# Final layernorm of the expert loop: the normalising step moves from GpSimd to the Vector engine, one trip late, with its semaphores recounted

A Trainium2 kernel in raw Bass, reviewed for correctness before it was run.

## The reference

~~~python
import numpy as np
import jax
import jax.numpy as jnp
def _softmax(x, axis=-1):
    return jax.nn.softmax(x, axis=axis)
def _gelu(x):
    return jax.nn.gelu(x, approximate=True)
def _silu(x):
    return jax.nn.silu(x)
def _sigmoid(x):
    return jax.nn.sigmoid(x)
def _layernorm(x, axis=-1, eps=1e-05):
    m = jnp.mean(x, axis=axis, keepdims=True)
    v = jnp.var(x, axis=axis, keepdims=True)
    return (x - m) / jnp.sqrt(v + eps)
def _scatter_add(tgt, idx, src, axis=0):
    return tgt.at[idx].add(src)
def _segment_sum(src, seg, n):
    return jax.ops.segment_sum(src, seg, n)
kernel_name = 'mk_seq_postln_d1_jaxref_r8_0e5d3e'
def setup_inputs(seed: int=0):
    np.random.seed(seed)
    _w = jnp.asarray
    def _L0_attn_setup():
        import jax, jax.numpy as jnp
        import numpy as np
        D_MODEL = 128
        N_HEADS = 16
        LATENT_HEADS = 8
        LATENT_DIM = 64
        N_LATENTS = 64
        WINDOW = 32
        HEAD_DIM = D_MODEL // N_HEADS
        LAT_HD = LATENT_DIM // LATENT_HEADS
        B, S = (2, 512)
        def _pool_to_latents(x):
            Bx, Sx, C = x.shape
            chunk = max(1, Sx // N_LATENTS)
            return x.reshape(Bx, N_LATENTS, chunk, C).mean(axis=2)
        def _local_window_attn(Q, K, V):
            Bx, H, Sx, D = Q.shape
            W = WINDOW
            nb = Sx // W
            Qb = Q.reshape(Bx, H, nb, W, D)
            Kp = jnp.pad(K, ((0, 0), (0, 0), (W, 0), (0, 0))).reshape(Bx, H, nb + 1, W, D)
            Vp = jnp.pad(V, ((0, 0), (0, 0), (W, 0), (0, 0))).reshape(Bx, H, nb + 1, W, D)
            Kw = jnp.concatenate([Kp[:, :, :-1], Kp[:, :, 1:]], axis=3)
            Vw = jnp.concatenate([Vp[:, :, :-1], Vp[:, :, 1:]], axis=3)
            i = jnp.arange(W)[:, None]
            j = jnp.arange(2 * W)[None, :]
            base = (j > i) & (j <= i + W)
            blk0 = (jnp.arange(nb) > 0)[:, None, None] | (j >= W)[None, :, :]
            mask = base[None, :, :] & blk0
            sc = jnp.einsum('bhnid,bhnjd->bhnij', Qb, Kw) / np.sqrt(D).astype(np.float32)
            sc = jnp.where(mask[None, None], sc, -jnp.inf)
            p = jax.nn.softmax(sc, axis=-1)
            out = jnp.einsum('bhnij,bhnjd->bhnid', p, Vw)
            return out.reshape(Bx, H, Sx, D)
        key = jax.random.key(seed)
        ks = jax.random.split(key, 11)
        std = 0.02
        w = lambda k, shp: jax.random.normal(k, shp, jnp.float32) * std
        return {'x': jax.random.normal(ks[0], (B, S, D_MODEL), jnp.float32), 'wq': w(ks[1], (D_MODEL, D_MODEL)), 'wk': w(ks[2], (D_MODEL, D_MODEL)), 'wv': w(ks[3], (D_MODEL, D_MODEL)), 'wgq': w(ks[4], (D_MODEL, LATENT_DIM)), 'wgk': w(ks[5], (D_MODEL, LATENT_DIM)), 'wgv': w(ks[6], (D_MODEL, LATENT_DIM)), 'r_out_w': w(ks[7], (LATENT_DIM, D_MODEL)), 'gate_local_w': w(ks[8], (N_HEADS, HEAD_DIM)), 'gate_remote_w': w(ks[9], (N_HEADS, HEAD_DIM)), 'w_out': w(ks[10], (D_MODEL, D_MODEL))}
    _L0_attn_in = _L0_attn_setup()
    def _L0_ffn_setup():
        import jax, jax.numpy as jnp
        import numpy as np
        HIDDEN = 128
        NUM_EXPERTS = 8
        TOP_K = 2
        B, S = (2, 256)
        key = jax.random.key(seed)
        k1, k2, k3, k4, k5 = jax.random.split(key, 5)
        d, dff, E = (HIDDEN, 4 * HIDDEN, NUM_EXPERTS)
        x = jax.random.normal(k1, (B, S, d), dtype=jnp.float32)
        W1 = jax.random.normal(k2, (E, d, dff), dtype=jnp.float32) * (1.0 / np.sqrt(d))
        b1 = jax.random.normal(k3, (E, dff), dtype=jnp.float32) * 0.01
        W2 = jax.random.normal(k4, (E, dff, d), dtype=jnp.float32) * (1.0 / np.sqrt(dff))
        b2 = jax.random.normal(k5, (E, d), dtype=jnp.float32) * 0.01
        return {'x': x, 'W1': W1, 'b1': b1, 'W2': W2, 'b2': b2}
    _L0_ffn_in = _L0_ffn_setup()
    _d = {'L0_attn_x': _L0_attn_in['x'], 'L0_attn_wq': _L0_attn_in['wq'], 'L0_attn_wk': _L0_attn_in['wk'], 'L0_attn_wv': _L0_attn_in['wv'], 'L0_attn_wgq': _L0_attn_in['wgq'], 'L0_attn_wgk': _L0_attn_in['wgk'], 'L0_attn_wgv': _L0_attn_in['wgv'], 'L0_attn_r_out_w': _L0_attn_in['r_out_w'], 'L0_attn_gate_local_w': _L0_attn_in['gate_local_w'], 'L0_attn_gate_remote_w': _L0_attn_in['gate_remote_w'], 'L0_attn_w_out': _L0_attn_in['w_out'], 'L0_ffn_W1': _L0_ffn_in['W1'], 'L0_ffn_b1': _L0_ffn_in['b1'], 'L0_ffn_W2': _L0_ffn_in['W2'], 'L0_ffn_b2': _L0_ffn_in['b2']}
    _x0 = _d['L0_attn_x']
    _d['L0_attn_x'] = jax.random.normal(jax.random.fold_in(jax.random.key(seed), 1), (4, 512, 128), dtype=_x0.dtype)
    del _x0
    return _d
def reference(L0_attn_x, L0_attn_wq, L0_attn_wk, L0_attn_wv, L0_attn_wgq, L0_attn_wgk, L0_attn_wgv, L0_attn_r_out_w, L0_attn_gate_local_w, L0_attn_gate_remote_w, L0_attn_w_out, L0_ffn_W1, L0_ffn_b1, L0_ffn_W2, L0_ffn_b2):
    def _L0_attn_ref(x, wq, wk, wv, wgq, wgk, wgv, r_out_w, gate_local_w, gate_remote_w, w_out):
        import jax, jax.numpy as jnp
        import numpy as np
        D_MODEL = 128
        N_HEADS = 16
        LATENT_HEADS = 8
        LATENT_DIM = 64
        N_LATENTS = 64
        WINDOW = 32
        HEAD_DIM = D_MODEL // N_HEADS
        LAT_HD = LATENT_DIM // LATENT_HEADS
        B, S = (2, 512)
        def _pool_to_latents(x):
            Bx, Sx, C = x.shape
            chunk = max(1, Sx // N_LATENTS)
            return x.reshape(Bx, N_LATENTS, chunk, C).mean(axis=2)
        def _local_window_attn(Q, K, V):
            Bx, H, Sx, D = Q.shape
            W = WINDOW
            nb = Sx // W
            Qb = Q.reshape(Bx, H, nb, W, D)
            Kp = jnp.pad(K, ((0, 0), (0, 0), (W, 0), (0, 0))).reshape(Bx, H, nb + 1, W, D)
            Vp = jnp.pad(V, ((0, 0), (0, 0), (W, 0), (0, 0))).reshape(Bx, H, nb + 1, W, D)
            Kw = jnp.concatenate([Kp[:, :, :-1], Kp[:, :, 1:]], axis=3)
            Vw = jnp.concatenate([Vp[:, :, :-1], Vp[:, :, 1:]], axis=3)
            i = jnp.arange(W)[:, None]
            j = jnp.arange(2 * W)[None, :]
            base = (j > i) & (j <= i + W)
            blk0 = (jnp.arange(nb) > 0)[:, None, None] | (j >= W)[None, :, :]
            mask = base[None, :, :] & blk0
            sc = jnp.einsum('bhnid,bhnjd->bhnij', Qb, Kw) / np.sqrt(D).astype(np.float32)
            sc = jnp.where(mask[None, None], sc, -jnp.inf)
            p = jax.nn.softmax(sc, axis=-1)
            out = jnp.einsum('bhnij,bhnjd->bhnid', p, Vw)
            return out.reshape(Bx, H, Sx, D)
        Bx, Sx, _ = x.shape
        chunk = max(1, Sx // N_LATENTS)
        Q = (x @ wq).reshape(Bx, Sx, N_HEADS, HEAD_DIM).transpose(0, 2, 1, 3)
        K = (x @ wk).reshape(Bx, Sx, N_HEADS, HEAD_DIM).transpose(0, 2, 1, 3)
        V = (x @ wv).reshape(Bx, Sx, N_HEADS, HEAD_DIM).transpose(0, 2, 1, 3)
        local = _local_window_attn(Q, K, V)
        GQ = (x @ wgq).reshape(Bx, Sx, LATENT_HEADS, LAT_HD).transpose(0, 2, 1, 3)
        GK = _pool_to_latents(x @ wgk).reshape(Bx, N_LATENTS, LATENT_HEADS, LAT_HD).transpose(0, 2, 1, 3)
        GV = _pool_to_latents(x @ wgv).reshape(Bx, N_LATENTS, LATENT_HEADS, LAT_HD).transpose(0, 2, 1, 3)
        lsc = jnp.einsum('bhsd,bhnd->bhsn', GQ, GK) / np.sqrt(LAT_HD).astype(np.float32)
        lmask = jnp.arange(N_LATENTS)[None, :] <= (jnp.arange(Sx) // chunk)[:, None]
        lsc = jnp.where(lmask[None, None], lsc, -jnp.inf)
        lp = jax.nn.softmax(lsc, axis=-1)
        rem = jnp.einsum('bhsn,bhnd->bhsd', lp, GV)
        rem = rem.transpose(0, 2, 1, 3).reshape(Bx, Sx, LATENT_DIM) @ r_out_w
        rem = rem.reshape(Bx, Sx, N_HEADS, HEAD_DIM).transpose(0, 2, 1, 3)
        gl = jax.nn.sigmoid(jnp.einsum('bhsd,hd->bhs', Q, gate_local_w))[..., None]
        gr = jax.nn.sigmoid(jnp.einsum('bhsd,hd->bhs', Q, gate_remote_w))[..., None]
        out = gl * local + gr * rem
        out = out.transpose(0, 2, 1, 3).reshape(Bx, Sx, D_MODEL)
        return out @ w_out
    def _L0_ffn_ref(x, W1, b1, W2, b2):
        import jax, jax.numpy as jnp
        import numpy as np
        HIDDEN = 128
        NUM_EXPERTS = 8
        TOP_K = 2
        B, S = (2, 256)
        Bm, Sm, d = x.shape
        E = W1.shape[0]
        x_flat = x.reshape(-1, d)
        h = jnp.mod(x_flat[:, :TOP_K].sum(axis=1).astype(jnp.int32), E)
        sel = jnp.stack([h, jnp.mod(h + 1, E)], axis=1)
        def step(acc, params):
            e, W1e, b1e, W2e, b2e = params
            w = jnp.any(sel == e, axis=1).astype(x.dtype) / TOP_K
            y = jnp.maximum(x_flat @ W1e + b1e, 0.0) @ W2e + b2e
            return (acc + w[:, None] * y, None)
        init = jnp.zeros_like(x_flat)
        out_flat, _ = jax.lax.scan(step, init, (jnp.arange(E), W1, b1, W2, b2))
        return out_flat.reshape(Bm, Sm, d)
    x = L0_attn_x
    x = _layernorm(x + _L0_attn_ref(x, L0_attn_wq, L0_attn_wk, L0_attn_wv, L0_attn_wgq, L0_attn_wgk, L0_attn_wgv, L0_attn_r_out_w, L0_attn_gate_local_w, L0_attn_gate_remote_w, L0_attn_w_out), axis=-1)
    x = _layernorm(x + _L0_ffn_ref(x, L0_ffn_W1, L0_ffn_b1, L0_ffn_W2, L0_ffn_b2), axis=-1)
    return x
_drawn_inputs = setup_inputs
def setup_inputs(seed=0):
    import zlib
    import numpy as np
    out = dict(_drawn_inputs(seed))
    spreads = {}
    factors = {'L0_attn_wq': 8.0,
     'L0_attn_wk': 7.371,
     'L0_attn_wv': 3.114,
     'L0_attn_wgq': 8.0,
     'L0_attn_wgk': 8.0,
     'L0_attn_wgv': 7.367,
     'L0_attn_r_out_w': 7.57,
     'L0_attn_gate_local_w': 8.0,
     'L0_attn_gate_remote_w': 8.0,
     'L0_attn_w_out': 2.752,
     'L0_ffn_b1': 8.0,
     'L0_ffn_b2': 8.0}
    for name, (base, spread) in spreads.items():
        noise = np.random.default_rng([zlib.crc32(name.encode()), seed]).standard_normal(out[name].shape)
        drawn = base * np.exp(spread * noise) if base else spread * noise
        out[name] = jnp.asarray(drawn.astype(out[name].dtype))
    for name, factor in factors.items():
        out[name] = (out[name] * factor).astype(out[name].dtype)
    return out
~~~

## The kernel before

This version passed the check below.

Parts that the change does not touch are left out, as marked.

~~~python
from contextlib import ExitStack
import concourse.bass as bass
from concourse import mybir
ALU = mybir.AluOpType
ACT = mybir.ActivationFunctionType
AX = mybir.AxisListType
F32 = mybir.dt.float32
BF16 = mybir.dt.bfloat16
I32 = mybir.dt.int32
U32 = mybir.dt.uint32
P = 128
NEG = -1.0e30
ROUND = 12582912.0
def bass_windowed_latent_attention_hash_moe(
    nc, x, wq, wk, wv, wgq, wgk, wgv, r_out_w, gate_l, gate_r, w_out, W1, b1, W2, b2, out, seg,
):
    NB, S, D = x.shape
    H, HD = gate_l.shape
    LD = wgq.shape[1]
    LH = LD // HD
    W = 32
    NL = 64
    CH = S // NL
    E, _, F = W1.shape
    FC = F // P
    KT_ = S // P
    T = NB * KT_
    BLK = P // W
    HP = H // 2
    LP = LH // 2
    PW = 2 * HD + 2
    SCALE = float(HD) ** -0.5
    EPS = 1e-5
    SEG = seg.shape[0] // E
    BA = FC // 2
    RING = 4
    XW = D + 1
    with ExitStack() as ctx:
        def sb(name, shape, dt=F32):
            return ctx.enter_context(nc.sbuf_tensor(name, shape, dt))
        def bank(name, dt=F32):
            return ctx.enter_context(nc.psum_tensor(name, [P, 512], dt))
        def sem(name):
            return ctx.enter_context(nc.semaphore(name))
# ... lines 45 to 62 left out
        KT = sb("KT", [P, 2, S])
        QT = sb("QT", [P, 2, S])
# ... lines 65 to 67 left out
        GQT = sb("GQT", [P, 2, S])
# ... lines 69 to 104 left out
        pos = sb("pos", [P, T], U32)
        padrows = sb("padrows", [P, XW])
        Z = E
        tiles = sb("tiles", [1, 4, Z + E + 1])
# ... lines 109 to 116 left out
        xs = sb("xs", [P, XW])
        xk = sb("xk", [P, RING * XW])
        xsT = sb("xsT", [P, P])
        ha = sb("ha", [P, FC, P])
        hb = sb("hb", [P, FC, P])
        ysum = sb("ysum", [P, D])
        y2 = sb("y2", [P, D])
        st2 = sb("st2", [P, 6])
        mv2 = sb("mv2", [P, 2])
        rstd2 = sb("rstd2", [P, 1])
        yo = sb("yo", [P, D])
        idx = sb("idx", [P, 1], U32)
        bS = [bank(f"bS{j}") for j in range(3)]
# ... lines 130 to 194 left out
        bn2 = sem("bn2")
        yo_ok = sem("yo_ok")
        out_in = sem("out_in")
        rs1 = sem("rs1")
        rs2 = sem("rs2")
        idx_ok = sem("idx_ok")
        chunks = [range(b * KT_, (b + 1) * KT_) for b in range(NB - 1)] + [range(T - KT_, T - 2), range(T - 2, T)]
        def others(t):
# ... lines 203 to 224 left out
        def expand(eng, dst, src, mask, n):
            return eng.tensor_tensor(
                dst, src.unsqueeze(1).to_broadcast([src.shape[0], n, src.shape[1]]),
                mask.unsqueeze(2).to_broadcast([src.shape[0], n, src.shape[1]]), ALU.mult)
        def ahead(eng, *sems, by=1):
            for s in sems:
                eng.sem_inc(s, by)
        @block.sync
        def _(sp):
# ... lines 234 to 248 left out
            sp.dma_start(seg.rearrange("(e s) w -> s e w", e=E)[0:P, :, :],
                         padrows[:].unsqueeze(1).to_broadcast([P, E, XW])).then_inc(padded, 16)
            for b in range(NB):
                sp.wait_ge(x_in[b], 16)
# ... lines 253 to 256 left out
            tail = load_table(sp, tail_table, [0], tails_ok, E * SEG - P)
            first = [0] + load_table(sp, tile_table, [1], table_ok, T + E)
            sp.wait_ge(scattered, 16 * T)
            def load(row, k):
                sp.dma_start(xs[:], seg[bass.ds(row, P), :]).then_inc(tile_in, 16)
                sp.dma_start(xk[:, bass.ds((k % RING) * XW, XW)], seg[bass.ds(row, P), :]).then_inc(kept, 16)
            for e in range(E):
                if e > 0:
                    tail += load_table(sp, tail_table, [e], tails_ok, E * SEG - P)
                    first += load_table(sp, tile_table, [e + 1], table_ok, T + E)
                with sp.Fori(first[e], first[e + 1]) as k:
                    sp.wait_ge(xT_up, k + 1)
                    sp.wait_ge(idx_ok, k + 1)
                    i = nc.s_assert_within(k - first[e], 0, T - 1,
                                           skip_runtime_bounds_check_because="a group has at most all T tiles")
                    load(nc.s_assert_within(tail[e] - i * P, 0, E * SEG - P,
                                            skip_runtime_bounds_check_because="rows of no token precede a group's"), k)
            sp.wait_ge(xT_up, first[E] + 1)
            sp.dma_start(xs[:], seg[(E - 1) * SEG:(E - 1) * SEG + P, :]).then_inc(tile_in, 16)
        @block.gpsimd
        def _(pool):
            count = [0]
            def link(ins):
                count[0] += 1
                ins.then_inc(pool_step, 1)
                pool.wait_ge(pool_step, count[0])
            def keep(v, base, pattern, mult, fill=0.0):
                link(nc.gpsimd.affine_select(out=v, in_=v, compare_op=ALU.is_ge, fill=fill, base=base,
                                             pattern=pattern, channel_multiplier=mult))
            link(nc.gpsimd.memset(ident[:], 0.0))
            nc.gpsimd.affine_select(out=ident[:], in_=ident[:], compare_op=ALU.not_equal, fill=1.0, base=0,
# ... lines 288 to 303 left out
            v = sel_l[0:W, :].rearrange("r (n q) -> r n q", q=W)
            link(nc.gpsimd.affine_select(out=v, in_=v, compare_op=ALU.not_equal, fill=1.0, base=0,
                                         pattern=[[0, BLK], [-1, W]], channel_multiplier=1))
            v = sel_l[W:2 * W, 0:W]
            link(nc.gpsimd.affine_select(out=v, in_=v, compare_op=ALU.not_equal, fill=1.0, base=0,
                                         pattern=[[-1, W]], channel_multiplier=1))
            keep(neg_l[0:W, :, :], -1, [[0, 2], [1, 2 * W]], -1, NEG)
            nc.gpsimd.affine_select(out=neg_l[0:W, :, :], in_=neg_l[0:W, :, :], compare_op=ALU.is_ge, fill=NEG, base=W,
                                    pattern=[[0, 2], [-1, 2 * W]], channel_multiplier=1).then_inc(masks_ok, 1)
            def latent_masks():
                nc.gpsimd.memset(neg_r[:], 0.0)
                link(nc.gpsimd.memset(sel_r[:], 0.0))
                link(nc.gpsimd.memset(sel_r[0:P // CH, :], 1.0))
                keep(sel_r[0:P // CH, :], 0, [[1, P]], -CH)
                keep(sel_r[0:P // CH, :], CH - 1, [[-1, P]], CH)
                nc.gpsimd.affine_select(
                    out=neg_r[0:P // CH, :, :], in_=neg_r[0:P // CH, :, :], compare_op=ALU.is_ge, fill=NEG, base=0,
                    pattern=[[P // CH, KT_], [-1, NL]], channel_multiplier=1).then_inc(masks_ok, 1)
            def routing_constants():
                nc.gpsimd.memset(ones[:], 1.0)
                link(nc.gpsimd.memset(before[:], 1.0))
                keep(before[:], -1, [[1, P]], -1)
                link(nc.gpsimd.memset(padrows[:], 0.0))
                nc.gpsimd.iota(padrows[:, D:XW].bitcast(I32), pattern=[[0, 1]], base=T * P,
                               channel_multiplier=0).then_inc(pad_ok, 1)
                link(nc.gpsimd.iota(eint[:, 0:E], pattern=[[SEG, E]], base=P, channel_multiplier=0))
                link(nc.gpsimd.iota(eint[:, E:], pattern=[[1, E]], base=-3 * E, channel_multiplier=0))
                link(nc.gpsimd.tensor_copy(efl[:], eint[:]))
                link(nc.gpsimd.tensor_copy(nextrow[:], efl[:, 0:E]))
                link(nc.gpsimd.iota(x1[:, :, D].bitcast(I32), pattern=[[P, T]], base=0, channel_multiplier=1))
            def gate_columns():
                pool.wait_ge(g_in, 32)
                for q in range(2):
                    nc.gpsimd.tensor_scalar(gmat[:, q * H:(q + 1) * H], blk16[:], gcol[:, q:q + 1], None,
                                            ALU.mult).then_inc(gmat_ok, 1)
            def expand_k(b):
                pool.wait_ge(pj_free, pj[("K", b)] + 1)
                expand(nc.gpsimd, Kx[:, b % 2, :, W:], KT[:, b % 2, :], slot4[:], 4).then_inc(kx_done, 1)
            def expand_q(b):
                pool.wait_ge(pj_free, pj[("Q", b)] + 1)
                expand(nc.gpsimd, Qg[:, b % 2, :, :], QT[:, b % 2, :], group4[:], 4).then_inc(qg_done, 1)
            def expand_gk(b):
                pool.wait_ge(pj_free, pj[("G", b)] + 1)
                expand(nc.gpsimd, GKx[:, b % 2, :, :], GKs[:, b % 2, :], blk16[:, 0:LH], LH).then_inc(gk_done, 1)
            def layernorm(t):
                q = t % 2
                pool.wait_ge(stats, t + 1)
                link(nc.gpsimd.tensor_scalar(rstd[:, q, :], mv[:, q, 1:2], EPS, None, ALU.add))
                ins = nc.gpsimd.tensor_tensor(rstd[:, q, :], rstd[:, q, :], half[:, 0:1], ALU.pow)
                if t == T - 1:
                    ins.then_inc(rstd_ok, 1)
                    return
                link(ins)
                nc.gpsimd.tensor_scalar(x1[:, t, 0:D], y[:, q, :], mv[:, q, 0:1], rstd[:, q, :],
                                        ALU.subtract, ALU.mult).then_inc(ln_done, 1)
            def scatter(c):
                pool.wait_ge(placed, c + 1)
                if c == 0:
                    pool.wait_ge(padded, 16)
                for t in chunks[c]:
                    pool.wait_ge(ln_done, t + 1)
                    nc.gpsimd.indirect_dma_start(seg, bass.IndirectOffsetOnAxis(ap=pos[:, t:t + 1], axis=0),
                                                 x1[:, t, :], None).then_inc(scattered, 16)
            pool.wait_ge(pj_free, pj[("Q", 0)] + 1)
            expand(nc.gpsimd, Qg[:, 0, :, 0:P], QT[:, 0, 0:P], group4[:], 4).then_inc(qg_done, 1)
            latent_masks()
            gate_columns()
            expand_gk(0)
            expand(nc.gpsimd, Qg[:, 0, :, P:], QT[:, 0, P:], group4[:], 4).then_inc(qg_done, 1)
            routing_constants()
            for t in range(T + 3):
                b, k = divmod(t, KT_)
                if t >= 3:
                    layernorm(t - 3)
                if b + 1 < NB and k < 3:
                    (expand_k, expand_q, expand_gk)[k](b + 1)
                if t == 1:
                    pool.wait_ge(b2_in, 16)
                    nc.gpsimd.tensor_tensor(b2s[:, 0:E - 1, :], b2r[:, 0:E - 1, :], b2r[:, 1:E, :],
                                            ALU.add).then_inc(b2_ok, 1)
                    nc.gpsimd.tensor_tensor(b2s[:, E - 1, :], b2r[:, E - 1, :], b2r[:, 0, :], ALU.add).then_inc(b2_ok, 1)
                if k == 0 and 2 <= b <= NB:
                    scatter(b - 2)
            scatter(NB - 1)
            scatter(NB)
            ahead(pool, idx_ok, yo_ok, rs1, rs2, by=RING)
            first = [0] + load_table(pool, tile_table, range(1, E + 1), table_ok, T + E)
            def store(rows):
                nc.gpsimd.indirect_dma_start(
                    out.rearrange("b s d -> (b s) d"), bass.IndirectOffsetOnAxis(ap=idx[:], axis=0), rows, None,
                    bounds_check=T * P - 1, oob_is_err=False).then_inc(out_in, 16)
            link(nc.gpsimd.tensor_copy(idx[:], padrows[:, D:XW].bitcast(U32)))
            store(padrows[:, 0:D])
            for e in range(E):
                with pool.Fori(first[e], first[e + 1]) as k:
                    pool.wait_ge(bn2, k + 1)
                    nc.gpsimd.tensor_tensor(rstd2[:], mv2[:, 1:2], half[:, 1:2], ALU.add).then_inc(rs1, 1)
                    pool.wait_ge(rs1, k + 1 + RING)
                    nc.gpsimd.tensor_tensor(rstd2[:], rstd2[:], half[:, 0:1], ALU.pow).then_inc(rs2, 1)
                    pool.wait_ge(rs2, k + 1 + RING)
                    pool.wait_ge(out_in, k * 16 + 16)
                    nc.gpsimd.tensor_copy(idx[:], xk[:, bass.ds((k % RING) * XW + D, 1)].bitcast(U32)).then_inc(idx_ok, 1)
                    nc.gpsimd.tensor_scalar(yo[:], y2[:], mv2[:, 0:1], rstd2[:, 0:1],
                                            ALU.subtract, ALU.mult).then_inc(yo_ok, 1)
                    pool.wait_ge(table_ok, 1)
                    pool.wait_ge(idx_ok, k + 1 + RING)
                    pool.wait_ge(yo_ok, k + 1 + RING)
                    store(yo[:])
            pool.wait_ge(table_ok, 1)
            pool.wait_ge(out_in, first[E] * 16 + 16)
        @block.scalar
        def _(act):
            act.dma_start(wk_s[:], wk).then_inc(wk_in, 16)
            act.dma_start(wq_s[:], wq).then_inc(wq_in, 16)
            def take(use):
                kind, n = use
                act.wait_ge(pj_ready, pj[use] + 1)
                q = n % 2
                src = early_bank.get(use, bJ)
                if kind == "xT":
                    i = nc.scalar.copy(xT[:, q, W:], src[:])
                elif kind == "K":
                    i = nc.scalar.copy(KT[:, q, :], src[:])
                elif kind == "Q":
                    i = nc.scalar.copy(QT[:, q, :], src[:])
                elif kind == "GQ":
                    i = nc.scalar.copy(GQT[:, q, :], src[:])
                elif kind == "B":
                    i = nc.scalar.copy(b1c[:], bJ[:, 0:E * FC])
                elif kind == "R":
                    if n >= 1:
                        act.wait_ge(placed, n)
                    m = (len(chunks[n]) + 1) * E
                    i = nc.scalar.copy(ranks[:].rearrange("p k e -> p (k e)")[:, 0:m], bJ[:, 0:m])
                elif kind == "V":
                    if n >= 2:
                        act.wait_ge(pv_done, 3 * (n - 1))
                    for c in range(2):
                        h = slice(64 * c, 64 * c + 64)
                        i = nc.scalar.copy(Vx[h, q, :, :, c * HD:(c + 1) * HD],
                                           bJ[h, 0:BLK * D // 2].rearrange("p (n a d) -> p n a d", n=BLK, d=HD))
                else:
                    nc.scalar.mul(GKs[:, q, :], src[:, 0:NL], 1.0 / CH)
                    for c in range(2):
                        h = slice(64 * c, 64 * c + 64)
                        nc.scalar.mul(GVx[h, q, :, c * HD:(c + 1) * HD],
                                      src[h, NL:NL + LD // 2].rearrange("p (a d) -> p a d", d=HD),
                                      1.0 / CH)
                    i = nc.scalar.activation(gex[:, q, :, :],
                                             src[:, P:P + KT_ * 2 * H].rearrange("p (k g) -> p k g", k=KT_),
                                             ACT.Exp, scale=-1.0)
                i.then_inc(pj_free, 1)
            def exp(t, j):
                act.wait_ge(shifted, 3 * t + j + 1)
                v = Pr[:, t % 2, j, :]
                nc.scalar.activation(v, v, ACT.Exp, scale=SCALE).then_inc(exped, 1)
            def turned_copy(t, j):
                u = 3 * t + j
                act.wait_ge(turned, u + 1)
                if t >= 1:
                    act.wait_ge(pv_done, u - 2)
                nc.scalar.copy(PTs[:, j, :, :], bT[u % 2][:].rearrange("p (c q) -> p c q", c=4)).then_inc(turned_out, 1)
            act.wait_ge(ident_ok, 1)
            nc.scalar.activation(warm[:], ident[0:1, 0:1], ACT.Exp)
            act.wait_ge(vconst_ok, 1)
            for use in first_uses:
                take(use)
            for t in range(T + 3):
                for j in range(2):
                    if 1 <= t <= T:
                        turned_copy(t - 1, j)
                if t >= 3:
                    act.wait_ge(attT_up, t - 2)
                    nc.scalar.copy(attT[:], aT).then_inc(attT_out, 1)
                if t < T:
                    take(("V", t))
                    for use in early_uses if t == 0 else []:
                        take(use)
                    exp(t, 0)
                    exp(t, 1)
                if 1 <= t <= T:
                    turned_copy(t - 1, 2)
                if 2 <= t < T + 2:
                    act.wait_ge(remT_up, t - 1)
                    nc.scalar.copy(remT[:], rT).then_inc(remT_out, 1)
                for use in others(t):
                    take(use)
                if t < T:
                    exp(t, 2)
            take(("R", NB))
            ahead(act, relu_a)
            first = [0] + load_table(act, tile_table, range(1, E + 1), table_ok, T + E)
            for e in range(E):
                a = (e + 1) % E
                with act.Fori(first[e], first[e + 1]) as k:
                    act.wait_ge(up_a, k + 1)
                    act.wait_ge(down, k + 1)
# ... lines 501 to 508 left out
        def _(dve):
# ... lines 510 to 534 left out
            def shift(t, j):
# ... lines 536 to 541 left out
                nc.vector.tensor_tensor(Pr[:, t % 2, j, :].rearrange("p (h k) -> p h k", h=8), s,
                                        mx[:, j, :].unsqueeze(2).to_broadcast([P, 8, 2 * W]),
                                        ALU.subtract).then_inc(shifted, 1)
            def normalise(t):
                q, b, k = t % 2, t // KT_, t % KT_
# ... lines 547 to 549 left out
                link(nc.vector.tensor_tensor(grs[:, q, :], rs[:, q, 0:HP, :].rearrange("p a c -> p (a c)"),
                                             gat[:, b % 2, k, 0:H], ALU.mult))
                nc.vector.tensor_tensor(
                    loc[:, q, :].rearrange("p (a c d) -> p a c d", c=2, d=HD),
                    pv[:, 0:HP, 0:2 * HD].rearrange("p a (c d) -> p a c d", c=2),
                    grs[:, q, :].rearrange("p (a c) -> p a c", c=2).unsqueeze(3).to_broadcast([P, HP, 2, HD]), ALU.mult)
                nc.vector.tensor_tensor(
                    rem[:, q, 0:LD].rearrange("p (a c d) -> p a c d", c=2, d=HD),
                    pv[:, HP:, 0:2 * HD].rearrange("p a (c d) -> p a c d", c=2),
                    rs[:, q, HP:, :].unsqueeze(3).to_broadcast([P, LP, 2, HD]), ALU.mult).then_inc(normed, 1)
            def gate(t):
                q, b, k = t % 2, t // KT_, t % KT_
# ... lines 562 to 564 left out
                link(nc.vector.tensor_tensor(
                    att0[:].rearrange("p (h d) -> p h d", d=HD), rM.rearrange("p (h d) -> p h d", d=HD),
                    gat[:, b % 2, k, H:].unsqueeze(2).to_broadcast([P, H, HD]), ALU.mult))
                nc.vector.tensor_tensor(att[:], att0[:], loc[:, q, :], ALU.add).then_inc(gated, 1)
            def residual(t):
# ... lines 570 to 578 left out
            def mark_rounded(c):
# ... lines 580 to 583 left out
                link(nc.vector.tensor_scalar(near[:, 0:m], tsum[:, 0:m], ROUND, -ROUND, ALU.add, ALU.add))
                link(nc.vector.tensor_tensor(off[:, 0:m], near[:, 0:m], tsum[:, 0:m], ALU.subtract))
            def mark_truncated(c):
                m = len(chunks[c])
                nc.vector.tensor_scalar(over[:, 0:m], off[:, 0:m], 0.0, None, ALU.is_gt)
                link(nc.vector.tensor_scalar(frac[:, 0:m], off[:, 0:m], 0.0, None, ALU.not_equal))
                link(nc.vector.tensor_tensor(near[:, 0:m], near[:, 0:m], over[:, 0:m], ALU.subtract))
                link(nc.vector.scalar_tensor_tensor(frac[:, 0:m], tsum[:, 0:m], 0.0, frac[:, 0:m], ALU.is_lt, ALU.mult))
                link(nc.vector.tensor_tensor(near[:, 0:m], near[:, 0:m], frac[:, 0:m], ALU.add))
            def mark_group(c):
                m = len(chunks[c])
                link(nc.vector.tensor_scalar(off[:, 0:m], near[:, 0:m], 1.0 / E, 3.0 - 0.5 + 0.5 / E, ALU.mult, ALU.add))
                link(nc.vector.tensor_scalar(off[:, 0:m], off[:, 0:m], ROUND, -ROUND, ALU.add, ALU.add))
                link(nc.vector.scalar_tensor_tensor(near[:, 0:m], off[:, 0:m], -float(E), near[:, 0:m],
                                                    ALU.mult, ALU.add))
                nc.vector.tensor_tensor(onehot[:, 0:m, :], near[:, 0:m].unsqueeze(2).to_broadcast([P, m, E]),
                                        efl[:, E:].unsqueeze(1).to_broadcast([P, m, E]),
                                        ALU.is_equal).then_inc(marked, 1)
            def mark(c):
                mark_rounded(c)
                mark_truncated(c)
                mark_group(c)
            def place(c):
                m = len(chunks[c])
                dve.wait_ge(marked, c + 1)
                dve.wait_ge(pj_free, pj[("R", c)] + 1)
                link(nc.vector.tensor_tensor(cand[:, 0:m, :], ranks[:, 0:m, :],
                                             nextrow[:].unsqueeze(1).to_broadcast([P, m, E]), ALU.add))
                link(nc.vector.tensor_tensor(cand[:, 0:m, :], cand[:, 0:m, :], onehot[:, 0:m, :], ALU.mult))
                link(nc.vector.tensor_reduce(posf[:, 0:m], cand[:, 0:m, :], AX.X, ALU.add))
                link(nc.vector.tensor_tensor(nextrow[:], nextrow[:], ranks[:, m, :], ALU.add))
                nc.vector.tensor_copy(pos[:, chunks[c].start:chunks[c].stop], posf[:, 0:m]).then_inc(placed, 1)
            def count_tiles():
                link(nc.vector.tensor_scalar(tiles[:, 3, 0:E], nextrow[0:1, :], -float(P), None, ALU.add))
                nc.vector.tensor_copy(tail_table[:], tiles[:, 3, 0:E]).then_inc(tails_ok, 1)
                n, m = tiles[:, 0, :], tiles[:, 1, :]
                link(nc.vector.tensor_tensor(m[:, Z + 1:], nextrow[0:1, :], efl[0:1, 0:E], ALU.subtract))
                link(nc.vector.tensor_scalar(m[:, Z + 1:], m[:, Z + 1:], 1.0 / P, 0.5 - 0.5 / P, ALU.mult, ALU.add))
                link(nc.vector.tensor_scalar(m[:, Z + 1:], m[:, Z + 1:], ROUND, -ROUND, ALU.add, ALU.add))
                link(nc.vector.tensor_scalar(n[:, Z + 1:], m[:, Z + 1:], 1.0, None, ALU.max))
                src, dst, d = n, m, 1
                while d <= E:
                    link(nc.vector.tensor_tensor(dst[:, Z:], src[:, Z:], src[:, Z - d:Z + E + 1 - d], ALU.add))
                    src, dst, d = dst, (tiles[:, 2, :] if dst is m else m), 2 * d
                nc.vector.tensor_copy(tile_table[:], src[:, Z:]).then_inc(table_ok, 1)
            pooled(0)
            dve.wait_ge(pj_free, pj[("K", 0)] + 1)
            dve.wait_ge(heads_ok, 1)
            for o in (slice(0, P), slice(P, S)):
                expand(nc.vector, Kx[:, 0, :, W + o.start:W + o.stop], KT[:, 0, o], slot4[:], 4).then_inc(kx_done, 1)
            for t in range(T + 3):
                b, k = divmod(t, KT_)
                if 2 <= t < T + 2:
                    normalise(t - 2)
                if t < T:
                    shift(t, 0)
                    if k == 1 and b + 1 < NB:
                        pooled(b + 1)
                    if k == 3 and 1 <= b < NB:
                        mark_rounded(b - 1)
                    shift(t, 1)
                    if k == 3 and 1 <= b < NB:
                        mark_truncated(b - 1)
                    if t == 0:
                        gates(0)
                    if k == 3 and b + 1 < NB:
                        gates(b + 1)
                if k == 0 and 2 <= b <= NB:
                    mark_group(b - 2)
                if t >= 3:
                    residual(t - 3)
                if t < T:
                    shift(t, 2)
                if 2 <= t < T + 2:
                    gate(t - 2)
                if t == T + 1:
                    mark(NB - 1)
                if k == 0 and 2 <= b <= NB:
                    place(b - 2)
            place(NB - 1)
            dve.wait_ge(rstd_ok, 1)
            q = (T - 1) % 2
            nc.vector.tensor_scalar(x1[:, T - 1, 0:D], y[:, q, :], mv[:, q, 0:1], rstd[:, q, :],
                                    ALU.subtract, ALU.mult).then_inc(ln_done, 1)
            mark(NB)
            place(NB)
            count_tiles()
            dve.wait_ge(b2_ok, 2)
            ahead(dve, xT_out, relu_b, biased, y_ok)
            first = [0] + load_table(dve, tile_table, range(1, E + 1), table_ok, T + E)
            def column_copy(k):
                dve.wait_ge(xT_up, k + 2)
                dve.wait_ge(up_b, k + 1)
                nc.vector.tensor_copy(xsT[:], bX[:, 0:P]).then_inc(xT_out, 1)
            column_copy(0)
            for e in range(E):
                a = (e + 1) % E
                with dve.Fori(first[e], first[e + 1]) as k:
                    dve.wait_ge(up_b, k + 2)
                    dve.wait_ge(down, k + 1)
                    for c in range(BA, FC):
                        nc.vector.tensor_scalar(hb[:, c, :], bC[:, c * P:(c + 1) * P], b1c[:, a * FC + c:a * FC + c + 1],
                                                0.0, ALU.add, ALU.max).then_inc(relu_b, 1)
                    column_copy(k + 1)
                    dve.wait_ge(down, k + 2)
                    nc.vector.tensor_tensor(ysum[:], bY[:, 0:D], b2s[:, e, :], ALU.add).then_inc(biased, 1)
                    dve.wait_ge(biased, k + 2)
                    dve.wait_ge(kept, k * 16 + 16)
                    dve.wait_ge(yo_ok, k + RING)
                    nc.vector.scalar_tensor_tensor(y2[:], ysum[:], 0.5, xk[:, bass.ds((k % RING) * XW, D)],
                                                   ALU.mult, ALU.add).then_inc(y_ok, 1)
                    dve.wait_ge(y_ok, k + 2)
                    nc.vector.bn_stats(st2[:], y2[:]).then_inc(bn1, 1)
                    dve.wait_ge(table_ok, 1)
                    dve.wait_ge(bn1, k + 1)
                    nc.vector.bn_aggr(mv2[:], st2[:]).then_inc(bn2, 1)
        @block.tensor
        def _(pe):
            mm = nc.tensor.matmul
            def half_heads(w, c):
                return w[:].rearrange("p (a c d) -> p a c d", c=2, d=HD)[:, :, c, :]
            def fill(use):
                kind, n = use
                if use in early_bank:
                    pe.wait_ge(pj_free, pj[("xT", 0)] + 1)
                elif use == ("V", 0):
                    pe.wait_ge(pj_free, pj[("xT", 0)] + 1)
                elif pj[use] >= 1:
                    pe.wait_ge(pj_free, pj[use])
                q = n % 2
                dst = early_bank.get(use, bJ)
                if kind == "xT":
                    pe.wait_ge(x_in[n], 16)
                    for i in range(KT_):
                        last = nc.tensor.transpose(bJ[:, i * P:(i + 1) * P], x_tok[:, n * KT_ + i, :], ident[:])
                elif kind == "K":
                    if n == 0:
                        pe.wait_ge(wk_in, 16)
                    last = mm(dst[:], wk_s[:], xT[:, q, W:], start=True, stop=True)
                elif kind == "Q":
                    if n == 0:
                        pe.wait_ge(wq_in, 16)
                    last = mm(dst[:], wq_s[:], xT[:, q, W:], start=True, stop=True)
                elif kind == "GQ":
                    if n == 0:
                        pe.wait_ge(wgq_in, 16)
                    last = mm(dst[:], wgq_s[:], xT[:, q, W:], start=True, stop=True)
                elif kind == "B":
                    pe.wait_ge(b_in, 16)
                    last = nc.tensor.transpose(bJ[:, 0:E * FC], b1r[:], ident[0:E * FC, 0:E * FC])
                elif kind == "R":
                    pe.wait_ge(marked, n + 1)
                    m = len(chunks[n])
                    oh = onehot[:].rearrange("p k e -> p (k e)")
                    mm(bJ[:, 0:m * E], before[:], oh[:, 0:m * E], start=True, stop=False, skip_group_check=True)
                    for i in range(1, m + 1):
                        last = mm(bJ[:, i * E:(m + 1) * E], ones[:], oh[:, 0:(m + 1 - i) * E], start=False,
                                  stop=(i == m), skip_group_check=True)
                elif kind == "G":
                    pe.wait_ge(xp_done, n + 1)
                    if n == 0:
                        pe.wait_ge(wg_in, 32)
                        pe.wait_ge(gmat_ok, 2)
                        pe.wait_ge(pj_free, pj[("Q", 0)] + 1)
                    mm(dst[:, 0:NL], wgk_s[:], xp[:, q, :], start=True, stop=True)
                    for r in range(BLK):
                        mm(dst[r * W:(r + 1) * W, NL:NL + LD // 2], xp[:, q, (r % 2) * W:(r % 2 + 1) * W],
                           half_heads(wgv_s, r // 2), start=True, stop=True)
                    for i in range(KT_):
                        last = mm(dst[:, P + i * 2 * H:P + (i + 1) * 2 * H], QT[:, q, i * P:(i + 1) * P], gmat[:],
                                  start=True, stop=True)
                else:
                    b, k = divmod(n, KT_)
                    for i in range(BLK):
                        o = k * P + i * W
                        for r in range(BLK):
                            w = o + (r % 2) * W
                            last = mm(bJ[r * W:(r + 1) * W, i * D // 2:(i + 1) * D // 2], xT[:, b % 2, w:w + W],
                                      half_heads(wv_s, r // 2), start=True, stop=True)
                last.then_inc(pj_ready, 1)
            def mask(t, j):
                if t == 0 and j != 1:
                    pe.wait_ge(masks_ok, 1 + j // 2)
                if t >= 1:
                    pe.wait_ge(shifted, 3 * t + j - 2)
                k = t % KT_
                if j < 2:
                    sel, neg = sel_l, neg_l[:, 1 if k == 0 else 0, :]
                else:
                    sel, neg = sel_r, neg_r[:, k, :]
                mm(bS[j][:], sel[:], neg.unsqueeze(1).to_broadcast([P, 8, 2 * W]),
                   start=True, stop=False, skip_group_check=True)
            def score_local(t, j):
                b, k = divmod(t, KT_)
                q = b % 2
                if t <= 1 and j == 0:
                    pe.wait_ge(kx_done, t + 1)
                    pe.wait_ge(qg_done, t + 1)
                elif k == 0 and j == 0:
                    pe.wait_ge(kx_done, b + 2)
                    pe.wait_ge(qg_done, b + 2)
                for g in range(2):
# ... lines 786 to 871 left out
            pe.wait_ge(f_in, 32)
            ahead(pe, xT_up, up_b, down)
            first = [0] + load_table(pe, tile_table, range(1, E + 1), table_ok, T + E)
            def columns(k):
                pe.wait_ge(tile_in, (k + 1) * 16)
# ... lines 877 to 879 left out
            for e in range(E):
                a = (e + 1) % E
                with pe.Fori(first[e], first[e + 1]) as k:
                    pe.wait_ge(xT_out, k + 2)
                    pe.wait_ge(relu_a, k * (FC + BA) + 1)
# ... lines 885 to 903 left out
_INS = ["L0_attn_x", "L0_attn_wq", "L0_attn_wk", "L0_attn_wv", "L0_attn_wgq", "L0_attn_wgk", "L0_attn_wgv",
        "L0_attn_r_out_w", "L0_attn_gate_local_w", "L0_attn_gate_remote_w", "L0_attn_w_out",
        "L0_ffn_W1", "L0_ffn_b1", "L0_ffn_W2", "L0_ffn_b2"]
def kernel(**inputs):
# ... lines 908 to 913 left out
    for name in _INS:
        a = _np.ascontiguousarray(inputs[name])
        arrays[f"in_{name}"] = a
        args.append(nc.dram_tensor(f"in_{name}", a.shape, _mybir.dt.from_np(a.dtype), kind="ExternalInput").ap())
    shape = inputs["L0_attn_x"].shape
    args.append(nc.dram_tensor("out0", shape, F32, kind="ExternalOutput").ap())
    n = shape[0] * shape[1]
    experts = inputs["L0_ffn_W1"].shape[0]
    args.append(nc.dram_tensor("groups", (experts * (n + P), P + 1), F32, kind="Internal").ap())
# ... lines 923 to 926 left out
~~~

## The change

The last step of each expert tile, `(y2 - mean) * rstd`, moves from the Pool queue to the Vector engine, so that Pool keeps only the small rstd arithmetic, the index copy and the store. The Vector engine runs it as `finish(k)` in the following trip, for tile k-1, so it does not stall on Pool's `pow`; one call after the loops serves the last tile. Zeroed `y2`, `mv2` and `rstd2` give the first call harmless input. A second out-of-range store of `padrows` keeps the `out_in` counts positive and linear in k.

~~~diff
--- before.py
+++ after.py
@@ -385,33 +385,31 @@
                 if k == 0 and 2 <= b <= NB:
                     scatter(b - 2)
             scatter(NB - 1)
             scatter(NB)
-            ahead(pool, idx_ok, yo_ok, rs1, rs2, by=RING)
+            ahead(pool, idx_ok, rs1, rs2, by=RING)
             first = [0] + load_table(pool, tile_table, range(1, E + 1), table_ok, T + E)
             def store(rows):
                 nc.gpsimd.indirect_dma_start(
                     out.rearrange("b s d -> (b s) d"), bass.IndirectOffsetOnAxis(ap=idx[:], axis=0), rows, None,
                     bounds_check=T * P - 1, oob_is_err=False).then_inc(out_in, 16)
             link(nc.gpsimd.tensor_copy(idx[:], padrows[:, D:XW].bitcast(U32)))
             store(padrows[:, 0:D])
+            store(padrows[:, 0:D])
             for e in range(E):
                 with pool.Fori(first[e], first[e + 1]) as k:
                     pool.wait_ge(bn2, k + 1)
                     nc.gpsimd.tensor_tensor(rstd2[:], mv2[:, 1:2], half[:, 1:2], ALU.add).then_inc(rs1, 1)
                     pool.wait_ge(rs1, k + 1 + RING)
                     nc.gpsimd.tensor_tensor(rstd2[:], rstd2[:], half[:, 0:1], ALU.pow).then_inc(rs2, 1)
-                    pool.wait_ge(rs2, k + 1 + RING)
-                    pool.wait_ge(out_in, k * 16 + 16)
+                    pool.wait_ge(out_in, k * 16 + 32)
                     nc.gpsimd.tensor_copy(idx[:], xk[:, bass.ds((k % RING) * XW + D, 1)].bitcast(U32)).then_inc(idx_ok, 1)
-                    nc.gpsimd.tensor_scalar(yo[:], y2[:], mv2[:, 0:1], rstd2[:, 0:1],
-                                            ALU.subtract, ALU.mult).then_inc(yo_ok, 1)
                     pool.wait_ge(table_ok, 1)
                     pool.wait_ge(idx_ok, k + 1 + RING)
-                    pool.wait_ge(yo_ok, k + 1 + RING)
+                    pool.wait_ge(yo_ok, k + 2)
                     store(yo[:])
             pool.wait_ge(table_ok, 1)
-            pool.wait_ge(out_in, first[E] * 16 + 16)
+            pool.wait_ge(out_in, first[E] * 16 + 32)
         @block.scalar
         def _(act):
             act.dma_start(wk_s[:], wk).then_inc(wk_in, 16)
             act.dma_start(wq_s[:], wq).then_inc(wq_in, 16)
@@ -669,13 +667,20 @@
             place(NB)
             count_tiles()
             dve.wait_ge(b2_ok, 2)
             ahead(dve, xT_out, relu_b, biased, y_ok)
+            for v in (y2[:], mv2[:], rstd2[:]):
+                link(nc.vector.memset(v, 0.0))
             first = [0] + load_table(dve, tile_table, range(1, E + 1), table_ok, T + E)
             def column_copy(k):
                 dve.wait_ge(xT_up, k + 2)
                 dve.wait_ge(up_b, k + 1)
                 nc.vector.tensor_copy(xsT[:], bX[:, 0:P]).then_inc(xT_out, 1)
+            def finish(k):
+                dve.wait_ge(rs2, k + RING)
+                dve.wait_ge(out_in, k * 16 + 16)
+                nc.vector.tensor_scalar(yo[:], y2[:], mv2[:, 0:1], rstd2[:, 0:1],
+                                        ALU.subtract, ALU.mult).then_inc(yo_ok, 1)
             column_copy(0)
             for e in range(E):
                 a = (e + 1) % E
                 with dve.Fori(first[e], first[e + 1]) as k:
@@ -684,20 +689,21 @@
                     for c in range(BA, FC):
                         nc.vector.tensor_scalar(hb[:, c, :], bC[:, c * P:(c + 1) * P], b1c[:, a * FC + c:a * FC + c + 1],
                                                 0.0, ALU.add, ALU.max).then_inc(relu_b, 1)
                     column_copy(k + 1)
+                    finish(k)
                     dve.wait_ge(down, k + 2)
                     nc.vector.tensor_tensor(ysum[:], bY[:, 0:D], b2s[:, e, :], ALU.add).then_inc(biased, 1)
                     dve.wait_ge(biased, k + 2)
                     dve.wait_ge(kept, k * 16 + 16)
-                    dve.wait_ge(yo_ok, k + RING)
                     nc.vector.scalar_tensor_tensor(y2[:], ysum[:], 0.5, xk[:, bass.ds((k % RING) * XW, D)],
                                                    ALU.mult, ALU.add).then_inc(y_ok, 1)
                     dve.wait_ge(y_ok, k + 2)
                     nc.vector.bn_stats(st2[:], y2[:]).then_inc(bn1, 1)
                     dve.wait_ge(table_ok, 1)
                     dve.wait_ge(bn1, k + 1)
                     nc.vector.bn_aggr(mv2[:], st2[:]).then_inc(bn2, 1)
+            finish(first[E])
         @block.tensor
         def _(pe):
             mm = nc.tensor.matmul
             def half_heads(w, c):
~~~

## The check

The check is the build for the chip, then a run in the instruction-level simulator with its race detector on. The run must end, and the outputs must be finite and agree with the reference within bounds. The ways it can end:

A. it passes
B. a data race: two accesses to the same memory (SBUF, PSUM or DRAM) that nothing orders, a PSUM bank conflict among them
C. a semaphore race: a wait that different increments can meet, or an increment or clear that is not ordered with a wait and can change what the wait sees
D. deadlock or hang: instructions wait on each other for ever, whether the build finds the cycle, the simulator stops, or the run times out
E. NaN or inf turns up in an output or on the way
F. wrong values: finite, but they differ from the reference by more than the check allows
G. a read of memory that was never written or still holds another tile's data, or an access out of bounds
H. the build refuses the kernel: no space, an operand or instruction that the hardware rules do not allow, or a check of the builder such as low-precision accumulation
I. the chip stops the program with an error

## The review, before the run

**Tile pairing.** `finish(k)` runs before trip k's `scalar_tensor_tensor` and `bn_aggr`. It therefore reads tile k-1's `y2`, `mv2` and `rstd2`. Its increment makes `yo_ok` k+1, so tile k's rows are ready at k+2, which is what Pool waits for. Pool's `idx` in trip k is tile k's, so index and rows match. With N = `first[E]`, the last Pool trip N-1 needs N+1, and `finish(first[E])` supplies it.

**yo.** Before `finish(k)` writes, the store of tile k-2 must be done. Two dummy stores give 32, and store j brings `out_in` to 32+16(j+1), so store k-2 gives 16k+16. That is exactly the wait. Store k-1 cannot have been issued, since it needs `yo_ok >= k+1` from this same call. For k >= 1 the wait therefore covers every increment issued so far.

**idx.** Pool waits `k * 16 + 32`, which is store k-1, before rewriting `idx`. At k=0 this covers both dummies. The closing wait `first[E] * 16 + 32` counts all stores.

**rstd2.** RAW: `rs2 >= k + RING` is 4 from `ahead` plus k pows, so tile k-1's pow is done. WAR: Pool's next write follows `bn2 >= k+1`, incremented by the `bn_aggr` issued after `finish(k)`. Dropping Pool's own `rs2` wait is safe: its next write to `rstd2` needs a `bn2` that lies behind a `finish` which waited for `rs2`.

**mv2, st2, y2.** The removed `yo_ok` wait also ordered `bn_aggr` of trip k-1 before the next writes of `st2` and `mv2`. The chain is now `bn2`, `rs1`, `rs2`, then the wait in `finish(k)`, which precedes both writes. Pool's read of `mv2` is covered by the same chain. `y2` is now touched only on the Vector engine. `wait_ge(biased, k + 2)` waits on a later instruction of that engine before `y2` is overwritten. The kernel already relies on such in-order completion, for example with `over` in `mark_truncated`.

**First trip.** The three memsets are linked, so the scalar operands are not read stale and nothing is uninitialised. `finish(0)` writes zeros that no store reads, because the dummies read `padrows`. Its `rs2 >= 4` is met by `ahead` alone.

**Deadlock.** Pool trip k now waits for Vector trip k+1, whose `column_copy(k + 2)` needs load k+2 and so `idx_ok >= k+3`. Pool has already raised `idx_ok` to k+5 before that wait. The waits of `finish(k + 1)` itself are for `rs2` of trip k, incremented earlier in the same Pool trip, and store k-1, already complete. No cycle closes.

**xk ring.** Slot reuse still waits for `idx_ok >= k+1`. The index copy still follows `bn2`, hence both the `kept` wait and the Vector read of the slot.

**Operands and numerics.** The same `tensor_scalar` form, with two fp32 [P,1] scalars, already runs on the Vector engine for tile T-1. The arithmetic is unchanged.

**Least trusted place.** The two `store(padrows[:, 0:D])` calls go out back to back on one semaphore, and `finish(0)` waits for 16 of their 32. The Trainium skill's DMA page warns that early completions of a second DMA can fill such a count. No data depends on which dummy finished: neither reads `yo`, and every index is T*P, above `bounds_check=T * P - 1`, so neither writes a row of `out`.

Could the detector object to the wait itself? The passing version already has this shape. `kept` for tile k+1 is queued without waiting for `kept` of tile k, while the Vector engine waits for `k * 16 + 16`. Both cases have a single issuing queue. The T scatters into `seg` likewise overlap on one queue.

Chances: A 80, B 4, C 9, D 2, E 1, F 2, G 1, H 1, I 0.

Forecast: A

## The result

The version failed with a semaphore race.

~~~text
SemaphoreRace: DVE (I-2715) waits for semaphore $169 out_in >= 16, which can be met by Pool (I-833) (incremented it to 16) and also by Pool (I-836) (incremented it to 32): on hardware the wait may pass after either.
~~~

## The repair

A later version passed the same check. Against the failing version:

~~~diff
--- before.py
+++ after.py
@@ -388,30 +388,31 @@
             scatter(NB)
             ahead(pool, idx_ok, rs1, rs2, by=RING)
             first = [0] + load_table(pool, tile_table, range(1, E + 1), table_ok, T + E)
             def store(rows):
                 nc.gpsimd.indirect_dma_start(
                     out.rearrange("b s d -> (b s) d"), bass.IndirectOffsetOnAxis(ap=idx[:], axis=0), rows, None,
                     bounds_check=T * P - 1, oob_is_err=False).then_inc(out_in, 16)
             link(nc.gpsimd.tensor_copy(idx[:], padrows[:, D:XW].bitcast(U32)))
             store(padrows[:, 0:D])
+            pool.wait_ge(out_in, 16)
             store(padrows[:, 0:D])
             for e in range(E):
                 with pool.Fori(first[e], first[e + 1]) as k:
                     pool.wait_ge(bn2, k + 1)
                     nc.gpsimd.tensor_tensor(rstd2[:], mv2[:, 1:2], half[:, 1:2], ALU.add).then_inc(rs1, 1)
                     pool.wait_ge(rs1, k + 1 + RING)
                     nc.gpsimd.tensor_tensor(rstd2[:], rstd2[:], half[:, 0:1], ALU.pow).then_inc(rs2, 1)
                     pool.wait_ge(out_in, k * 16 + 32)
                     nc.gpsimd.tensor_copy(idx[:], xk[:, bass.ds((k % RING) * XW + D, 1)].bitcast(U32)).then_inc(idx_ok, 1)
                     pool.wait_ge(table_ok, 1)
                     pool.wait_ge(idx_ok, k + 1 + RING)
-                    pool.wait_ge(yo_ok, k + 2)
+                    pool.wait_ge(yo_ok, k + 1 + RING)
                     store(yo[:])
             pool.wait_ge(table_ok, 1)
             pool.wait_ge(out_in, first[E] * 16 + 32)
         @block.scalar
         def _(act):
             act.dma_start(wk_s[:], wk).then_inc(wk_in, 16)
             act.dma_start(wq_s[:], wq).then_inc(wq_in, 16)
             def take(use):
                 kind, n = use
@@ -662,18 +663,19 @@
             dve.wait_ge(rstd_ok, 1)
             q = (T - 1) % 2
             nc.vector.tensor_scalar(x1[:, T - 1, 0:D], y[:, q, :], mv[:, q, 0:1], rstd[:, q, :],
                                     ALU.subtract, ALU.mult).then_inc(ln_done, 1)
             mark(NB)
             place(NB)
             count_tiles()
             dve.wait_ge(b2_ok, 2)
             ahead(dve, xT_out, relu_b, biased, y_ok)
+            ahead(dve, yo_ok, by=RING - 1)
             for v in (y2[:], mv2[:], rstd2[:]):
                 link(nc.vector.memset(v, 0.0))
             first = [0] + load_table(dve, tile_table, range(1, E + 1), table_ok, T + E)
             def column_copy(k):
                 dve.wait_ge(xT_up, k + 2)
                 dve.wait_ge(up_b, k + 1)
                 nc.vector.tensor_copy(xsT[:], bX[:, 0:P]).then_inc(xT_out, 1)
             def finish(k):
                 dve.wait_ge(rs2, k + RING)
~~~

## Which parts matter

Each of these was run through the same check:

- only the part of the repair at lines 397 to 397 (from `store(padrows[:, 0:D])`) of the failing version: passed the check
- only the part of the repair at lines 408 to 408 (from `pool.wait_ge(yo_ok, k + 2)`) of the failing version: failed with a semaphore race, as before
- only the part of the repair at lines 671 to 671 (from `for v in (y2[:], mv2[:], rstd2[:]):`) of the failing version: failed with a semaphore race, as before

## Why

The fault lies in the priming of `out_in`. The change issues `store(padrows[:, 0:D])` twice in a row on Pool. Each call ends in `.then_inc(out_in, 16)`, and no wait stands between them. Both stores can be in flight together on one semaphore.

The Vector engine waits in `finish(k)` with `dve.wait_ge(out_in, k * 16 + 16)`. For k = 0 that is 16. It is the only wait on `out_in` for that value in the printed code: the Pool waits start at 32. The last `finish(first[E])` also asks for far more than 16, because `count_tiles` gives every expert at least one tile.

The two stores bring the count to 16 and then to 32. The tool's message names two Pool increments with exactly these values, and says the Vector engine's wait for 16 can be met by either. Reaching 16 therefore does not mean that the first store is finished.

The other trips do not have this defect.

- For k = 1 the wait is 32, which needs both dummy stores in full. The first real store cannot be issued yet, since it waits for `yo_ok >= 2`, and that increment comes from `finish(1)` itself.
- For larger k the same argument holds. The wait in `finish(k)` equals every increment that can have been issued by then.
- Pool's own waits, `k * 16 + 32` and `first[E] * 16 + 32`, also ask for the full total issued.

Only k = 0 asks for part of what may be in flight.

The line that matters is `pool.wait_ge(out_in, 16)` between the two dummy stores. Run alone, this part passed the check. The second store is now issued only after the first has delivered its 16, so only the first can meet a wait for 16.

This is a real ordering and not a way of hiding the message: the count now has one meaning. It protects no data, however. `finish(0)` writes `yo`, and both dummy stores read `padrows` and `idx`.

The other two parts have nothing to do with the fault. Each alone failed with the same race. Together they shift `yo_ok` by `RING - 1`, which is 3. `finish(k)` then leaves the count at k + 4 instead of k + 1, and Pool waits for k + 5 instead of k + 2. Both forms mean that `finish(k + 1)` is done.

The evidence does not settle one point. `kept` seems to allow two increments in flight beside a wait for the first, and the detector did not object to it in the passing versions. Part of the loop on the Tensor engine is left out, and no run shows why that case is accepted.

## On a chip

No harm follows on a chip as far as the code shows: if the wait for 16 passes early, `finish(0)` only writes zeros to `yo`, which neither dummy store reads, and every later wait on `out_in` asks for the full total. The early pass itself is possible there, since the Trainium skill's page "DMA: Bandwidth & Descriptors" says that two DMAs sharing a semaphore can fill a count with partial completions of both.

## The review in hindsight

The review found the exact place, with the right numbers: "`finish(0)` waits for 16 of their 32". It named the rule and then argued it away.

Two steps went wrong. "No data depends on which dummy finished" is true, but it answers a data race; case C asks, among other things, whether different increments can meet one wait. Then "The passing version already has this shape" rested on two analogies. The scatters do not fit: in the printed code their semaphore is awaited only as `sp.wait_ge(scattered, 16 * T)`, the full total, so overlap cannot blur it. The `kept` case is closer, but why the detector accepts it was not worked out, so it could not vouch for a pair of stores on a different queue.

A better comparison was `out_in` itself. In the old kernel Pool waited `k * 16 + 16` before every store in the loop, so no two of its increments were ever in flight. The change broke that discipline in the priming alone. The review's own sentence, "For k >= 1 the wait therefore covers every increment issued so far", left out the one trip that fails.

## What to carry to other kernels

When a change adds an extra priming DMA to a semaphore, list each wait on that semaphore next to the total that may have been issued by then. Where a wait asks for less than that total, check whether each DMA is issued only after the one before it has completed; if not, different increments may meet the wait. That no data is at stake does not excuse it before the detector. A wait for the full total, as on `scattered`, is not a precedent for a wait on a part.
